# A change to a kernel

A Trainium2 kernel in raw Bass. Each change is traced through the code before it is run; then its result is given, and at the end why.

## The inputs

The reference program's inputs, by name, type and shape:

~~~text
L0_attn_hidden_states: float32 [8, 256, 256]
L0_attn_wq: float32 [256, 2048]
L0_attn_wk: float32 [256, 512]
L0_attn_wv: float32 [256, 512]
L0_attn_wo: float32 [2048, 256]
L0_attn_query_scale: float32 [128]
L0_attn_key_scale: float32 [128]
L0_ffn_Wg: float32 [8, 256, 256]
L0_ffn_Wu: float32 [8, 256, 256]
L0_ffn_Wd: float32 [8, 256, 256]
L0_ffn_Ga: float32 [2, 256, 64]
L0_ffn_Gb: float32 [2, 64, 256]
L0_ffn_Ua: float32 [2, 256, 64]
L0_ffn_Ub: float32 [2, 64, 256]
L0_ffn_Da: float32 [2, 256, 64]
L0_ffn_Db: float32 [2, 64, 256]
L0_ffn_Wr: float32 [256, 8]
L0_ffn_temperature: float32 [1]
L0_c: float32 [8, 256]
L0_wmod: float32 [256, 1536]
~~~

## The kernel

This version passes the check below. Parts that the changes do not touch are left out, as marked.

~~~python
from contextlib import ExitStack
import numpy as np
import concourse.bass as bass
from concourse import mybir
F32 = mybir.dt.float32
F32R = mybir.dt.float32r
ALU = mybir.AluOpType
ACT = mybir.ActivationFunctionType
AX_X = mybir.AxisListType.X
P = 128
B, S, E = 8, 256, 256
H, KV, D = 16, 4, 128
# ... lines 13 to 15 left out
NE, F, R, NL = 8, 256, 64, 2
TT = S // P
KT = E // P
NT = B * TT
SLOTS = H // 2
QKV = (2 * KV + H) * D
CHUNK = 512
CHUNKS = QKV // CHUNK
CENTER = 1.0 / np.e
LOWER, UPPER = 0.5 - float(np.log(4.0 / 3.0)), 0.5
SCALE = 1.0 / float(np.sqrt(D)) / CAP
ORDER = (NL, NL + 1, *range(NL), *range(NL + 2, NE))
# ... lines 28 to 31 left out
NP = len(PROJ)
ROT = [u for u in PROJ if u[0] != "v"]
NR = len(ROT)
NQ = NR - TT
RING = 4
# ... lines 37 to 45 left out
LATE = NT // 4 - 1
TILES = [(e, n) for e in range(2) for n in range(LATE)] + [(0, LATE), (1, LATE)] + [(e, n) for e in range(2, NE) for n in range(NT // 4)]
FIRST_OF = {e: min(m for m, tile in enumerate(TILES) if tile[0] == e) for e in range(NE)}
LAST_OF = {e: max(m for m, tile in enumerate(TILES) if tile[0] == e) for e in range(NE)}
SLOT_UP = {59: [0], 60: [1], 61: [2], 62: [3], 63: [4], 64: [5, 6], 65: [7]}
SLOT_DOWN = {61: [0], 62: [1], 63: [2], 64: [3], 65: [4, 5]}
NEXT = 4
# ... lines 53 to 64 stand in the diff
    return ROT.index(PROJ[p])
def live(s):
    return 0 <= s < ALL
def units_of(s):
    b, i = divmod(s, SLOTS)
    first = [(0, p) for p in FIRST_PROJ.get(s, ())]
    return first + [(b + later, p) for later, p in SLOT_PROJ[i] if 0 < b + later < B]
def turns_of(s):
    b, i = divmod(s, SLOTS)
    first = [(0, r) for r in FIRST_TURN.get(s, ())]
# ... lines 75 to 105 left out
def down_before(d):
    m, half = divmod(d, 2)
    return max((2 * w + half for w in range(m) if TILES[w][1] == TILES[m][1]), default=None)
def build(nc, a, out):
    ctx = ExitStack()
    at = [-(-nc.sbuf_base // 32) * 32]
    def place(name, shape, dt, offset):
        return nc.alloc_sbuf_tensor_at(name, shape, dt, offset=offset)
    def sb(name, shape, dt=F32):
        offset = at[0]
        at[0] += -(-4 * int(np.prod(shape[1:])) // 32) * 32
        return place(name, shape, dt, offset)
    def ps(name, shape):
        return ctx.enter_context(nc.psum_tensor(name, shape, F32))
    def sem(name):
        return ctx.enter_context(nc.semaphore(name))
    with ctx:
        x_all = sb("x_all", [P, NT, E])
# ... lines 124 to 126 left out
        mv2 = sb("mv2", [P, NT, 2])
        veps2 = sb("veps2", [P, NT])
        rstd2 = sb("rstd2", [P, NT])
        wr = sb("wr", [P, KT, NE])
# ... lines 131 to 137 stand in the diff
        stats = sb("stats", [P, TT, 6])
        mv = sb("mv", [P, TT, 2])
        veps = sb("veps", [P, TT])
# ... lines 141 to 149 left out
        wo_at = at[0]
        wo_hi = sb("wo_hi", [P, H, E], F32R)
# ... lines 152 to 164 left out
        probs_at = at[0]
# ... lines 166 to 169 left out
        y_at = at[0]
# ... lines 171 to 173 left out
        w_at = at[0]
# ... lines 175 to 178 left out
        rows_at = at[0]
        rows = sb("rows", [P, RING, 4, D])
        sq_at = at[0]
# ... lines 182 to 187 left out
        raw_at = at[0]
        raw_e = sb("raw_e", [P, 2, 6, F])
        h2f_at = at[0]
        h2f = [sb(f"h2f{b}", [P, KT, S]) for b in range(4)]
        BLOCK, HALF = 4 * KT * CHUNK, 4 * 6 * F
        raw_p = place("raw_p", [P, CHUNKS, KT, CHUNK], F32, wo_at)
        spare = place("spare", [P, 4, 2 * E], F32, h2f_at)
        h2f += [place(f"h2f{b}", [P, KT, S], F32, raw_at + HALF + (b - 4) * BLOCK // 2) for b in (4, 5)]
        h2f += [place("h2f6", [P, KT, S], F32, w_at + 4 * BLOCK + HALF), place("h2f7", [P, KT, S], F32, probs_at)]
        h2_hi = [place(f"h2_hi{n}", [P, KT, 2 * S], F32R, w_at + n * BLOCK) for n in range(4)]
        h2_lo = [place(f"h2_lo{n}", [P, KT, 2 * S], F32R, w_at + (CHUNKS + n) * BLOCK) for n in range(4)]
        we_hi = [place("we_hi0", [P, 6, F], F32R, k_at[0]), place("we_hi1", [P, 6, F], F32R, w_at + 4 * BLOCK)]
        we_lo = [place("we_lo0", [P, 6, F], F32R, k_at[0] + HALF), place("we_lo1", [P, 6, F], F32R, w_at + (CHUNKS + 4) * BLOCK)]
        silu = place("silu", [P, 2, 2 * S], F32, prod_at)
        mid = place("mid", [P, 2, 2 * S], F32, prod_at + 4 * 4 * S)
# ... lines 203 to 214 stand in the diff
        raw_o = raw_e[:].rearrange("p a m f -> p (a m f)").rearrange("p (r k n) -> p r k n", r=RAW_RING, k=KT)
        def raw_w(c):
            kind, n = LOADS[c]
            return raw_p[:, n] if kind == "w" else raw_o[:, n % RAW_RING]
        wmod_sb = x_all[:, TT:TT + 6 * KT, :].rearrange("p (k j) e -> p k (j e)", k=KT)
        grow, gabs, gsgn, gfin = (spare[0:B, n, :] for n in range(4))
        gates_dram = nc.dram_tensor("gate_rows_dram", (B, 2 * E), F32, kind="Internal").ap()
# ... lines 222 to 226 left out
        ps_g = [ps_proj[:, 0, :], ps_s[:, 0, :]]
        ps_u = [ps_proj[:, 1, :], ps_s[:, 1, :]]
        ps_d = [ps_turn[:, 1, :], ps_o[:]]
# ... lines 230 to 239 left out
        out_done = sem("out_done")
# ... lines 241 to 247 left out
        gates_b_in = sem("gates_b_in")
# ... lines 249 to 269 left out
        rope_turned = sem("rope_turned")
# ... lines 271 to 296 left out
        h2_split = sem("h2_split")
        small_in = sem("small_in")
        logits_ready = sem("logits_ready")
        logits_read = sem("logits_read")
        router_act = sem("router_act")
        router = sem("router")
        low_ready = sem("low_ready")
        we_added = sem("we_added")
        we_hi_done = sem("we_hi_done")
        we_split = sem("we_split")
        gu_ready = sem("gu_ready")
        silu_done = sem("silu_done")
        smooth_done = sem("smooth_done")
        mid_done = sem("mid_done")
        mid_hi_done = sem("mid_hi_done")
# ... lines 312 to 318 stand in the diff
        def _(sp):
            sp.dma_start(wmod_sb[:, :, 0:2 * E], a["wmod"][:, :, 0:2 * E]).then_inc(wmod_in[0], 16)
            for c in range(2):
                sp.dma_start(raw_w(c), a["wqkv"][:, LOADS[c][1]]).then_inc(raw_in[c], 16)
            sp.dma_start(ident[:], a["ident"]).then_inc(ident_in, 16)
            sp.dma_start(cs[:], a["cs"]).then_inc(cs_in, 16)
            for c in range(2, CHUNKS):
                sp.dma_start(raw_w(c), a["wqkv"][:, LOADS[c][1]]).then_inc(raw_in[c], 16)
                if c == 3:
                    sp.dma_start(wmod_sb[:, :, 2 * E:], a["wmod"][:, :, 2 * E:]).then_inc(wmod_in[1], 16)
            for c in range(CHUNKS, CHUNKS + RAW_RING):
                sp.dma_start(raw_w(c), a["wo"][:, LOADS[c][1]]).then_inc(raw_in[c], 16)
            sp.wait_ge(mod_rows, 1)
            sp.dma_start(x_all[:, TT:NT, :], a["x"][:, TT:NT, :]).then_inc(x_in[1], 16)
            sp.dma_start(wr[:], a["wr"]).then_inc(small_in, 16)
            sp.dma_start(tri[:], a["tri"]).then_inc(small_in, 16)
            sp.dma_start(temp[:], a["temp"]).then_inc(small_in, 16)
            sp.wait_ge(w_lo_done, CHUNKS + 1)
            sp.dma_start(raw_w(CHUNKS + RAW_RING), a["wo"][:, RAW_RING]).then_inc(raw_in[CHUNKS + RAW_RING], 16)
            sp.wait_ge(gate_rows, 5)
            sp.dma_start(gates_dram, gfin).then_inc(gates_out, 16)
            sp.wait_ge(gates_out, 16)
            def gate(b):
                sp.dma_start(gates_a[:, b % 2, :], gates_dram[b, 0:E].unsqueeze(0).broadcast_to([P, E])).then_inc(gates_in[b % 2], 16)
            def expert(e):
                sp.dma_start(raw_e[:, e % 2], a["we"][:, e]).then_inc(expert_in[e % 2], 16)
            gate(0)
            gate(1)
            sp.wait_ge(w_lo_done, len(LOADS))
            expert(0)
            for b in range(2, B):
# ... lines 350 to 355 stand in the diff
            sp.wait_ge(y_ready, B)
            sp.dma_start(lowA[:], a["lowA"]).then_inc(low_in, 16)
            sp.dma_start(lowB[:], a["lowB"]).then_inc(low_in, 16)
            sp.dma_start(gates_b[:], gates_dram[:, E:2 * E].unsqueeze(0).broadcast_to([P, B, E])).then_inc(gates_b_in, 16)
# ... lines 360 to 369 stand in the diff
                pe.matmul(dst, hi, w_h, start=first, stop=False, skip_group_check=True)
                pe.matmul(dst, hi, w_l, start=False, stop=False, skip_group_check=True)
                return pe.matmul(dst, lo, w_h, start=False, stop=last, skip_group_check=True)
            def modulation_columns(dst, blocks):
                for j, block_of in enumerate(blocks):
                    for et in range(KT):
                        for k in range(KT):
                            at = block_of * E + et * P
                            mm = pe.matmul(dst[:, (2 * j + et) * B:(2 * j + et + 1) * B], wmod_sb[:, k, at:at + P],
                                           scT[:, k, :], start=(j == 0 and et == 0 and k == 0), stop=(k == KT - 1),
                                           skip_group_check=True)
                mm.then_inc(mod_cols, 1)
            def bank_free(n, bank):
# ... lines 383 to 390 left out
                elif kind == "l":
                    pe.wait_ge(logits_read, of[0] + 1)
# ... lines 393 to 398 left out
            def turn_h(b):
# ... lines 400 to 404 left out
                for k in range(KT):
                    for t in range(TT):
                        mm = pe.transpose(ps_turn[:, bank, k * S + t * P:k * S + (t + 1) * P], xn[:, t, k * P:(k + 1) * P], ident[:])
                mm.then_inc(h_turned, 1)
            def turn_rows(b, r):
# ... lines 410 to 412 left out
                for i in range(4):
                    mm = pe.transpose(ps_turn[:, bank, i * P:(i + 1) * P], rows[:, (NR * b + r) % RING, i, :], ident[:])
                mm.then_inc(rope_turned, 1)
            def turn_o(s):
# ... lines 417 to 419 left out
                for t in range(TT):
                    for h in range(2):
                        mm = pe.transpose(ps_turn[:, bank, (2 * t + h) * P:(2 * t + h + 1) * P], o_rows[:, t, h, :], ident[:])
                mm.then_inc(o_turned, 1)
            def project(b, p):
# ... lines 425 to 436 left out
                for k in range(KT):
                    mm = three(ps_proj[:, u % 2, :], h_hi[:, k, t * P:(t + 1) * P], h_lo[:, k, t * P:(t + 1) * P],
                               w_hi[:, c, k, :], w_lo[:, c, k, :], k == 0, k == KT - 1)
                mm.then_inc(proj_ready, 1)
            def scores(s):
# ... lines 442 to 447 left out
                for t in range(TT):
                    q = slice(2 * pair, 2 * pair + 2)
                    mm = three(ps_s[:, t, :], kT_hi[b % 2][:, t, g, :], kT_lo[b % 2][:, t, g, :],
# ... lines 451 to 453 left out
            def weighted(s, t):
# ... lines 455 to 462 left out
                for h in range(2):
                    for k in range(TT):
                        at = (2 * k + h) * S + t * P
                        mm = pe.matmul(ps_o[:, h * (D + 1):(h + 1) * (D + 1)], probs[:, s % 2, at:at + P],
# ... lines 467 to 469 left out
            def out_proj(s):
# ... lines 471 to 476 left out
                for t in range(TT):
                    for h in range(2):
                        mm = three(ps_y[:, t * E:(t + 1) * E], oT_hi[:, t, h, :], oT_lo[:, t, h, :],
# ... lines 480 to 483 left out
            def turn_h2(b):
# ... lines 485 to 487 left out
                for k in range(KT):
                    for t in range(TT):
                        mm = pe.transpose(ps_turn[:, bank, k * S + t * P:k * S + (t + 1) * P], xn[:, t, k * P:(k + 1) * P], ident[:])
                mm.then_inc(h2_turned, 1)
            def router_logits(b):
# ... lines 493 to 496 left out
                for t in range(TT):
                    for k in range(KT):
                        mm = pe.matmul(ps_turn[:, bank, t * NE:(t + 1) * NE], h2f[b][:, k, t * P:(t + 1) * P], wr[:, k, :],
                                       start=(t == 0 and k == 0), stop=(k == KT - 1), skip_group_check=True)
                mm.then_inc(logits_ready, 1)
            def up(g):
# ... lines 503 to 506 left out
                if e == 0:
                    pe.wait_ge(h2_split, 1 + max(BATCH_OF_H2.index(b) for b in (2 * n, 2 * n + 1)))
                pair = up_pair(g)
                if (was := last_with(up_pair, g)) is not None:
                    pe.wait_ge(mid_done, was + 1)
                elif pair == 0:
                    pe.wait_ge(rotated, NR * B)
                else:
                    pe.wait_ge(exp_done, ALL)
                for dst, w0 in ((ps_g[pair], 0), (ps_u[pair], 2)):
                    for k in range(KT):
                        mm = three(dst, we_hi[e % 2][:, w0 + k, f * P:(f + 1) * P], we_lo[e % 2][:, w0 + k, f * P:(f + 1) * P],
                                   h2_hi[n][:, k, :], h2_lo[n][:, k, :], k == 0, k == KT - 1)
                    mm.then_inc(gu_ready, 1)
            def down(d):
                m, half = divmod(d, 2)
                e, n = TILES[m]
                bank = down_bank(d)
                pe.wait_ge(we_split, 3 * e + 3)
                pe.wait_ge(mid_split, 2 * m + 2)
                if (was := last_with(down_bank, d)) is not None:
                    pe.wait_ge(acc_done, 2 * was + 2)
                elif bank == 0:
                    bank_free(len(TURN_LIST), 1)
                else:
# ... lines 532 to 540 stand in the diff
                if i == 0:
                    pe.wait_ge(low_in, 32)
                    pe.wait_ge(y_gated, B)
                elif i == 1:
# ... lines 545 to 547 left out
                for k in range(KT):
                    mm = pe.matmul((ps_y[:], ps_turn[:, 0, :])[i % 2][:, k * F:(k + 1) * F], lowA[:, e, m3, k * P:(k + 1) * P],
                                   lowB[:, e, m3, :], start=(k == 0), stop=True, skip_group_check=True)
                mm.then_inc(low_ready, 1)
# ... lines 552 to 597 left out
            for j, block_of in enumerate((2, 5)):
                for k in range(KT):
                    mm = pe.matmul(ps_y[0:B, j * E:(j + 1) * E], scT[:, k, :],
# ... lines 601 to 622 left out
        def _(act):
# ... lines 624 to 629 left out
            def split_w(c):
                kind, n = LOADS[c]
                dst = w_hi[:, n] if kind == "w" else wo_hi[:, 4 * n:4 * n + 4, :].rearrange("p (k h) e -> p k (h e)", k=KT)
# ... lines 633 to 665 left out
            def k_head(b, r):
# ... lines 667 to 672 left out
                act.activation(kT_hi[b % 2][:, r], ps_turn[:, bank, :].rearrange("p (h q) -> p h q", h=KV), ACT.Copy,
                               scale=kcol[:, 0:1]).then_inc(k_hi, 1)
# ... lines 675 to 711 left out
            def split_e(e, m3):
                sl = slice(2 * m3, 2 * m3 + 2)
                if e in LOW:
                    act.wait_ge(we_added, 3 * LOW[e] + m3 + 1)
                else:
                    act.wait_ge(expert_in[e % 2], 16 * (e // 2 + 1))
                if e == 0:
                    act.wait_ge(pv_ready, TT * SLOTS * (B - 1))
                elif e == 1:
                    act.wait_ge(proj_ready, NP * B)
                elif m3 < 2:
                    act.wait_ge(gu_ready, 4 * LAST_OF[e - 2] + 4)
                else:
                    act.wait_ge(down_ready, 2 * LAST_OF[e - 2] + 2)
                act.activation(we_hi[e % 2][:, sl, :], raw_e[:, e % 2, sl, :], ACT.Copy).then_inc(we_hi_done, 1)
            def gate_of(g):
                f, pair = g % 2, up_pair(g)
                act.wait_ge(gu_ready, 2 * g + 1)
                if g >= 2:
                    act.wait_ge(mid_done, g - 1)
                if g < SMOOTH:
                    act.activation(silu[:, f, :], ps_g[pair], ACT.Tanh, scale=0.5).then_inc(silu_done, 1)
                else:
                    act.activation(silu[:, f, :], ps_g[pair], ACT.Silu).then_inc(silu_done, 1)
            def mid_head(g):
                m, f = divmod(g, 2)
                act.wait_ge(mid_done, g + 1)
# ... lines 739 to 753 stand in the diff
                    soft(s)
                if live(s - 2):
                    o_head(s - 2)
# ... lines 757 to 760 left out
                for bb, p in units[:1]:
                    square(bb, p)
                for bb, r in turns[:1]:
                    turned(bb, r)
                for bb, p in units[1:]:
                    square(bb, p)
                for bb, r in turns[1:]:
                    turned(bb, r)
                for g in SLOT_UP.get(s, ())[:1]:
                    gate_of(g)
                if (b2 := second(s, 5)) is not None:
# ... lines 772 to 774 left out
                for b2 in SLOT_H2.get(s, ()):
                    h2_head(b2)
                for e, m3 in SLOT_EXPERT.get(s, ()):
                    split_e(e, m3)
                for g in SLOT_UP.get(s, ())[:1]:
# ... lines 780 to 788 stand in the diff
            def columns(n, src):
                cols = src[:, 0:4 * B].rearrange("p (j b) -> p b j", b=B)
                act.wait_ge(mod_cols, n + 1)
# ... lines 792 to 805 left out
            for m in range(NEXT, len(TILES)):
                gate_of(2 * m)
                if m == NEXT + 1:
                    h2_head(B - 1)
                gate_of(2 * m + 1)
                if m == NEXT:
                    modulate2(B - 1)
                mid_head(2 * m)
# ... lines 814 to 823 stand in the diff
                dve.wait_ge(x_in[0] if b == 0 else x_in[1], 16)
                if b:
                    dve.wait_ge(ln_rstd, b)
                for t in range(TT):
                    dve.bn_stats(stats[:, t, :], x_all[:, TT * b + t, :]).then_inc(ln_dve, 1)
# ... lines 829 to 833 left out
            def norm_rows(b):
# ... lines 835 to 839 left out
                for t in range(TT):
                    dve.tensor_scalar(xn[:, t, :], x_all[:, TT * b + t, :], mv[:, t, 0:1], rstd[:, t:t + 1],
                                      ALU.subtract, ALU.mult).then_inc(ln_done, 1)
# ... lines 843 to 851 left out
            def rotate(b, p):
# ... lines 853 to 856 left out
                src = ps_proj[:, (NP * b + p) % 2, :].rearrange("p (h d) -> p h d", h=4).unsqueeze(1).broadcast_to([P, 2, 4, D])
# ... lines 858 to 872 left out
            def turned_tail(b, r):
                kind, g, t = ROT[r]
                bank = bank_of(("r", b, r))
                src = ps_turn[:, bank, :].rearrange("p (h q) -> p h q", h=4)
                if kind == "k":
                    dve.wait_ge(k_hi, TT * b + r + 1)
                    dve.scalar_tensor_tensor(kT_lo[b % 2][:, r], src, kcol[:, 0:1], kT_hi[b % 2][:, r],
                                             ALU.mult, ALU.subtract).then_inc(k_split, 1)
                else:
                    q = slice(t * P, (t + 1) * P)
                    dve.wait_ge(q_hi, NQ * b + r - TT + 1)
                    dve.tensor_tensor(qT_lo[g % 2][:, :, q], src, qT_hi[g % 2][:, :, q], ALU.subtract).then_inc(q_split, 1)
            def normalise(s, t):
                o = ps_o[:, 0:2 * (D + 1)].rearrange("p (h d) -> p h d", h=2)
                dve.wait_ge(pv_ready, TT * s + t + 1)
                dve.reciprocal(rden[:, t, :], o[:, :, D]).then_inc(rden_done, 1)
# ... lines 889 to 891 left out
                dve.tensor_tensor(o_rows[:, t], o[:, :, 0:D], rden[:, t, :].unsqueeze(2).broadcast_to([P, 2, D]),
                                  ALU.mult).then_inc(o_rows_ready, 1)
            def o_tail(s):
                bank = bank_of(("o", s))
# ... lines 896 to 906 stand in the diff
                dve.wait_ge(x_updated, b + 1)
                for t in range(TT):
                    dve.bn_stats(stats2[:, t, :], x_all[:, TT * b + t, :]).then_inc(x2_stats, 1)
# ... lines 910 to 913 left out
            def gate_values():
                dve.wait_ge(gate_rows, 1)
                dve.scalar_tensor_tensor(gabs, grow, -1.0, grow, ALU.mult, ALU.max).then_inc(gate_rows, 1)
                dve.tensor_scalar(gsgn, grow, 0.0, 2.0, ALU.is_ge, ALU.mult).then_inc(gate_rows, 1)
                dve.wait_ge(gate_rows, 3)
                dve.tensor_scalar(gsgn, gsgn, -1.0, None, ALU.add).then_inc(gate_rows, 1)
                dve.wait_ge(gate_rows, 4)
                dve.scalar_tensor_tensor(gfin, gabs, 0.25, gsgn, ALU.max, ALU.mult).then_inc(gate_rows, 1)
            def second_rows(b):
                dve.wait_ge(ln2_rstd, b + 1)
                dve.wait_ge(h_turned, min(b + 3, B))
                for t in range(TT):
                    tt = TT * b + t
                    dve.tensor_scalar(xn[:, t, :], x_all[:, tt, :], mv2[:, tt, 0:1], rstd2[:, tt:tt + 1],
                                      ALU.subtract, ALU.mult).then_inc(ln2_done, 1)
            def read_logits(b):
                bank = bank_of(("l", b))
                dve.wait_ge(logits_ready, b + 1)
                dve.tensor_copy(r_log[:, TT * b:TT * b + TT, :],
                                ps_turn[:, bank, 0:TT * NE].rearrange("p (t e) -> p t e", e=NE)).then_inc(logits_read, 1)
            def h2_tail(b):
                cols = slice(b % 2 * S, (b % 2 + 1) * S)
                dve.wait_ge(h2_hi_done, 1 + BATCH_OF_H2.index(b))
                dve.tensor_tensor(h2_lo[b // 2][:, :, cols], h2f[b][:], h2_hi[b // 2][:, :, cols], ALU.subtract).then_inc(h2_split, 1)
            def fold(i):
                low, m3 = divmod(i, 3)
                e = [of for of, n in LOW.items() if n == low][0]
                sl = slice(2 * m3, 2 * m3 + 2)
                dve.wait_ge(expert_in[e % 2], 16 * (e // 2 + 1))
# ... lines 943 to 953 stand in the diff
                dve.wait_ge(silu_done, g + 1)
                if g >= 2:
                    dve.wait_ge(mid_split, g - 1)
                if g < SMOOTH:
                    dve.scalar_tensor_tensor(mid[:, f, :], silu[:, f, :], 1.0, ps_g[pair], ALU.add, ALU.mult).then_inc(smooth_done, 1)
                    dve.wait_ge(smooth_done, g + 1)
                    dve.tensor_tensor(mid[:, f, :], ps_u[pair], mid[:, f, :], ALU.mult).then_inc(mid_done, 1)
                else:
                    dve.tensor_tensor(mid[:, f, :], ps_u[pair], silu[:, f, :], ALU.mult).then_inc(mid_done, 1)
            def mid_tail(g):
                m, f = divmod(g, 2)
                dve.wait_ge(mid_hi_done, g + 1)
                if g < SMOOTH:
                    dve.scalar_tensor_tensor(mid_lo[:, m % 2, f, :], mid[:, f, :], 0.5, mid_hi[:, m % 2, f, :],
                                             ALU.mult, ALU.subtract).then_inc(mid_split, 1)
                else:
                    dve.tensor_tensor(mid_lo[:, m % 2, f, :], mid[:, f, :], mid_hi[:, m % 2, f, :], ALU.subtract).then_inc(mid_split, 1)
            def accumulate(d):
# ... lines 972 to 1053 stand in the diff
                    o_tail(s - 2)
                for bb, p in pending:
                    inverse(bb, p)
                if live(s - 1):
                    normalise(s - 1, 1)
                for bb, p in units[:1]:
                    rotate(bb, p)
                for bb, r in turns[:1]:
                    turned_tail(bb, r)
                for bb, p in units[:1]:
                    inverse(bb, p)
                for bb, p in units[1:]:
# ... lines 1066 to 1071 stand in the diff
                    norm_rows(b + 1)
                if (b2 := second(s, 4)) is not None:
                    second_rows(b2)
                if (b2 := second(s, 6)) is not None:
# ... lines 1076 to 1080 left out
                for c in SLOT_SPLIT.get(s, ()):
                    split_w(c)
                for g in SLOT_UP.get(s, ())[:1]:
# ... lines 1084 to 1097 stand in the diff
                return units[1:]
            norm_stats(0)
            norm_rows(0)
            dve.wait_ge(qks_in, 16)
            dve.scalar_tensor_tensor(kcol[:], qks[:, 0:1], SCALE, qks[:, 1:2], ALU.mult, ALU.mult).then_inc(prologue_done, 1)
# ... lines 1103 to 1106 left out
            split_w(1)
            pending = []
            for s in range(FIRST, LAST + 1):
# ... lines 1110 to 1115 stand in the diff
                product(2 * m)
                if m == NEXT:
                    second_rows(B - 1)
                product(2 * m + 1)
                mid_tail(2 * m)
                mid_tail(2 * m + 1)
                if m == NEXT + 1:
                    h2_tail(B - 1)
# ... lines 1124 to 1141 stand in the diff
                pool.wait_ge(ln_dve, 4 * b + 4)
                if b:
                    pool.wait_ge(ln_done, 2 * b)
                pool.tensor_tensor(veps[:], mv[:, :, 1], powers[:, 8:8 + TT], ALU.add).then_inc(veps_done, 1)
                pool.wait_ge(veps_done, b + 1)
                pool.tensor_tensor(rstd[:], veps[:], powers[:, 4:4 + TT], ALU.pow).then_inc(ln_rstd, 1)
            def inv_std2(b):
                part = slice(TT * b, TT * b + TT)
                pool.wait_ge(x2_aggr, TT * b + TT)
                pool.tensor_tensor(veps2[:, part], mv2[:, part, 1], powers[:, 8:8 + TT], ALU.add).then_inc(ln2_veps, 1)
                pool.wait_ge(ln2_veps, b + 1)
                pool.tensor_tensor(rstd2[:, part], veps2[:, part], powers[:, 4:4 + TT], ALU.pow).then_inc(ln2_rstd, 1)
            def norm_of(b, p):
# ... lines 1155 to 1162 left out
                pool.tensor_tensor(roote[:, n % 2, :], root[:, n % 2, :], powers[:, 12:16], ALU.add).then_inc(eps_added, 1)
            def unit_rows(b, p):
# ... lines 1165 to 1170 left out
                pool.tensor_tensor(whole, whole, turned, ALU.add).then_inc(rot_sum, 1)
                pool.wait_ge(rot_sum, n + 1)
                pool.wait_ge(rnorm_ready, n + 1)
                if n >= RING:
                    pool.wait_ge(rope_turned, n + 1 - RING)
                pool.tensor_tensor(rows[:, n % RING], prod[:, n % 2, 0], rnorm[:, n % 2, :].unsqueeze(2).broadcast_to([P, 4, D]),
                                   ALU.mult).then_inc(rows_ready, 1)
            def apply_mask(s):
                cross = [probs[:, s % 2, at:at + 2 * S].rearrange("p (h q) -> p h q", h=2) for at in (0, 2 * S)]
                pool.wait_ge(exp_done, s + 1)
                late, early = cross[0][:, :, P:S], cross[1][:, :, 0:P]
                pool.affine_select(late, late, pattern=[[0, 2], [-1, P]], base=0, channel_multiplier=1,
# ... lines 1183 to 1188 stand in the diff
                if i == 1 and 0 <= b < B - 1:
                    inv_std(b + 1)
                if (b2 := second(s, 4)) is not None:
                    inv_std2(b2)
                for bb, p in pending:
                    unit_rows(bb, p)
                if live(s):
                    apply_mask(s)
                for bb, p in units[:1]:
                    norm_of(bb, p)
# ... lines 1199 to 1204 stand in the diff
            pool.wait_ge(powers_in, 16)
            inv_std(0)
            pending = []
# ... lines 1208 to 1213 stand in the diff
    ang = np.outer(np.arange(S, dtype=np.float32), inv_freq).astype(np.float32)
    ang = np.concatenate([ang, ang], axis=-1)
    cos, sin = np.cos(ang).astype(np.float32), np.sin(ang).astype(np.float32)
    sin[:, half:] *= -1.0
    powers = np.empty((P, 16), np.float32)
    powers[:, :4], powers[:, 4:8], powers[:, 8:12], powers[:, 12:] = 0.5, -0.5, LN_EPS, EPS
    number = np.array(ORDER)
    tri = np.ascontiguousarray(np.broadcast_to((number[None, :] < number[:, None]).astype(np.float32), (P, NE, NE)))
    return {
        "cs": np.ascontiguousarray(np.stack([cos, sin], axis=1).reshape(TT, P, 2, D).transpose(1, 0, 2, 3)),
        "powers": powers, "tri": tri, "ident": np.eye(P, dtype=np.float32),
# ... lines 1225 to 1256 left out
~~~

## The check

Each version is built for the chip and then run in the instruction-level simulator with its race detector on. The run must end, and the outputs must be finite and agree with the reference within bounds. A version can fail by a data race, a semaphore race, a deadlock, NaN or inf, wrong values, a read of memory that it has not written, or a refusal by the build. The simulator fills memory that was never written with NaN and refuses most reads of bytes that still belong to an earlier tile.

## Change 1, to the kernel above

~~~diff
--- before.py
+++ after.py
@@ -53,12 +53,14 @@
 SMOOTH = 14
 SLOT_H2 = {56: [0], 57: [1], 59: [2, 4], 60: [3, 5], 63: [6]}
 SLOT_EXPERT = {57: [(0, 0)], 58: [(0, 1)], 60: [(0, 2)], 62: [(1, 0), (1, 1)], 63: [(1, 2)]}
-SLOT_ROUTE = {59: [0], 60: [1, 2]}
-LATE_ROUTE = {NEXT + 1: [0], NEXT + 2: [1, 2]}
-LOW_STEPS = {NEXT + 1: [0], NEXT + 2: [1, 2], NEXT + 4: [3], NEXT + 5: [4, 5]}
-EXPERT_STEPS = {FIRST_OF[e] - 1 if e == 2 else FIRST_OF[e] - 2: [e] for e in range(2, NE)}
-TOKENS = (slice(0, 4 * LATE), slice(4 * LATE, NT))
-STEPS = 28
+ROUTE_FROM = {g: 16 * g + 24 for g in range(LATE)}
+SLOT_ROUTE = {ROUTE_FROM[g] + at: (g, n) for g in range(LATE) for n, at in enumerate((0, 2, 4, 5, 6))}
+SLOT_ROUTE_EXP = {ROUTE_FROM[g] + at: (g, n) for g in range(LATE) for n, at in enumerate((1, 3))}
+LATE_ROUTE = {NEXT + 1: [0], NEXT + 2: [1, 2, 3, 4]}
+LOW_STEPS = {NEXT + 1: [0, 1], NEXT + 2: [2], NEXT + 4: [3], NEXT + 5: [4, 5]}
+EXPERT_STEPS = {FIRST_OF[e] - 2: [(e, 0), (e, 1), (e, 2)] for e in range(3, NE)}
+EXPERT_STEPS |= {FIRST_OF[2] - 2: [(2, 0), (2, 1)], FIRST_OF[2] - 1: [(2, 2)]}
+STEPS = 27
 BATCH_OF_H2 = [b for s in sorted(SLOT_H2) for b in SLOT_H2[s]] + [B - 1]
 SHARED = 60
 def rot_of(p):
@@ -131,7 +133,8 @@
         temp = sb("temp", [P, 1])
         tri = sb("tri", [P, NE, NE])
         r_log = sb("r_log", [P, NT, NE])
-        r_fb = sb("r_fb", [P, NT, NE])
+        r_a, r_b, r_c, r_w, r_fb = (sb(f"r_{v}", [P, 4, NE]) for v in ("a", "b", "c", "w", "fb"))
+        r_s = sb("r_s", [P, 8, 4])
         r_wf = sb("r_wf", [P, NT, NE])
         kcol = sb("kcol", [P, 1])
         stats2 = sb("stats2", [P, TT, 6])
@@ -203,12 +206,9 @@
         mid_hi = place("mid_hi", [P, 2, 2, 2 * S], F32R, rows_at)
         mid_lo = place("mid_lo", [P, 2, 2, 2 * S], F32R, sq_at)
         acc = [place(f"acc{n}", [P, 4, E], F32, offset) for n, offset in enumerate((hf_at, qT_at, qT_at + 4 * 4 * E, k_at[1]))]
-        r_at = w_at + (CHUNKS + 4) * BLOCK + HALF
-        r_a, r_b, r_c, r_w = (place(f"r_{v}", [P, NT, NE], F32, r_at + n * 4 * NT * NE) for n, v in enumerate("abcw"))
-        EARLY = 4 * LATE
-        r_gt = [place("r_gt0", [P, EARLY, NE, NE], F32, rows_at + BLOCK), place("r_gt1", [P, 4, NE, NE], F32, probs_at + BLOCK)]
-        r_eq = [place("r_eq0", [P, EARLY, NE, NE], F32, sq_at + BLOCK), place("r_eq1", [P, 4, NE, NE], F32, probs_at + BLOCK + 1024)]
-        r_s = [place("r_s0", [P, 8, NT], F32, y_at), place("r_s1", [P, 8, NT], F32, probs_at + BLOCK + 2048)]
+        r_gt = [place(f"r_gt{n}", [P, 4, NE, NE], F32, offset) for n, offset in enumerate((raw_at + 10240, h2f_at, probs_at + BLOCK))]
+        r_eq = [place(f"r_eq{n}", [P, 4, NE, NE], F32, offset + 1024) for n, offset in enumerate((raw_at + 10240, h2f_at, probs_at + BLOCK))]
+        part = place("part", [P, 2, E], F32, h2f_at + 2048)
         lowA = place("lowA", [R, NL, 3, E], F32, wo_at)
         lowB = place("lowB", [R, NL, 3, E], F32, wo_at + 4 * NL * 3 * E)
         gates_b = place("gates_b", [P, B, E], F32, wo_at + 4 * H * E)
@@ -312,7 +312,9 @@
         mid_split = sem("mid_split")
         down_ready = sem("down_ready")
         acc_done = sem("acc_done")
-        final_mul = sem("final_mul")
+        last_ready = sem("last_ready")
+        base_mul = sem("base_mul")
+        base_done = sem("base_done")
         final_add = sem("final_add")
         block = ctx.enter_context(nc.Block())
         @block.sync
@@ -350,6 +352,7 @@
                 sp.wait_ge(y_gated, b - 1)
                 gate(b)
             sp.wait_ge(h2_split, 1 + max(BATCH_OF_H2.index(b) for b in (4, 5)))
+            sp.wait_ge(router, 2 * STEPS)
             expert(1)
             sp.wait_ge(we_split, 3)
             expert(2)
@@ -360,10 +363,13 @@
             for e in range(3, NE):
                 sp.wait_ge(we_split, 3 * (e - 1))
                 expert(e)
-            for n in range(4):
-                sp.wait_ge(final_add, n + 1)
+            for n in range(LATE):
+                sp.wait_ge(final_add, 4 * n + 4)
                 sp.dma_start(out[:, 4 * n:4 * n + 4, :], acc[n][:]).then_inc(out_done, 16)
-            sp.wait_ge(out_done, 64)
+            for at_t in range(4):
+                sp.wait_ge(final_add, 4 * LATE + at_t + 1)
+                sp.dma_start(out[:, 4 * LATE + at_t, :], acc[LATE][:, at_t, :]).then_inc(out_done, 16)
+            sp.wait_ge(out_done, 16 * (LATE + 4))
         @block.tensor
         def _(pe):
             def three(dst, hi, lo, w_h, w_l, first, last):
@@ -532,9 +538,15 @@
                     pe.wait_ge(o_rows_ready, TT * ALL)
                 for t in range(2):
                     at_t = slice((2 * half + t) * P, (2 * half + t + 1) * P)
+                    dst = ps_d[bank][:, t * E:(t + 1) * E]
+                    if d == 2 * len(TILES) - 1 and t == 1:
+                        mm.then_inc(last_ready, 1)
+                        pe.wait_ge(mid_done, d)
+                        dst = ps_g[1][:, 0:E]
                     for f in range(2):
-                        mm = three(ps_d[bank][:, t * E:(t + 1) * E], mid_hi[:, m % 2, f, at_t], mid_lo[:, m % 2, f, at_t],
-                                   we_hi[e % 2][:, 4 + f, :], we_lo[e % 2][:, 4 + f, :], t == 0 and f == 0, f == 1)
+                        mm = three(dst, mid_hi[:, m % 2, f, at_t], mid_lo[:, m % 2, f, at_t],
+                                   we_hi[e % 2][:, 4 + f, :], we_lo[e % 2][:, 4 + f, :],
+                                   f == 0 and (t == 0 or d == 2 * len(TILES) - 1), f == 1)
                 mm.then_inc(down_ready, 1)
             def low_rank(i):
                 e, m3 = divmod(i, 3)
@@ -739,15 +751,14 @@
                 if m >= 2:
                     act.wait_ge(down_ready, 2 * m - 2)
                 act.activation(mid_hi[:, m % 2, f, :], mid[:, f, :], ACT.Copy, scale=0.5 if g < SMOOTH else 1.0).then_inc(mid_hi_done, 1)
-            def route(part, stage):
-                tt, base = TOKENS[part], STEPS * part
+            def route(g, stage):
                 if stage == 0:
-                    act.wait_ge(router, base + 3)
-                    act.activation(r_b[:, tt, :], r_a[:, tt, :], ACT.Exp, scale=-1.0).then_inc(router_act, 1)
-                else:
-                    act.wait_ge(router, base + 9)
-                    act.activation(r_w[:, tt, :], r_c[:, tt, :], ACT.Exp, scale=-1.0 / 0.1).then_inc(router_act, 1)
-                    act.activation(r_fb[:, tt, :], r_c[:, tt, :], ACT.Exp, scale=-1.0 / 0.3).then_inc(router_act, 1)
+                    act.wait_ge(router, STEPS * g + 2)
+                    act.activation(r_b[:], r_a[:], ACT.Exp, scale=-1.0).then_inc(router_act, 1)
+                else:
+                    act.wait_ge(router, STEPS * g + 8)
+                    act.activation(r_w[:], r_c[:], ACT.Exp, scale=-1.0 / 0.1).then_inc(router_act, 1)
+                    act.activation(r_fb[:], r_c[:], ACT.Exp, scale=-1.0 / 0.3).then_inc(router_act, 1)
             def slot(s):
                 units, turns = units_of(s), turns_of(s)
                 if live(s):
@@ -780,9 +791,8 @@
                     mid_head(g)
                 for c in SLOT_SPLIT.get(s, ()):
                     split_w(c)
-                for stage in SLOT_ROUTE.get(s, ()):
-                    if stage < 2:
-                        route(0, stage)
+                if s in SLOT_ROUTE_EXP:
+                    route(*SLOT_ROUTE_EXP[s])
                 for g in SLOT_UP.get(s, ())[1:]:
                     gate_of(g)
                     mid_head(g)
@@ -814,10 +824,9 @@
                 mid_head(2 * m + 1)
                 for stage in LATE_ROUTE.get(m, ()):
                     if stage < 2:
-                        route(1, stage)
-                for e in EXPERT_STEPS.get(m, ()):
-                    for m3 in range(3):
-                        split_e(e, m3)
+                        route(LATE, stage)
+                for e, m3 in EXPERT_STEPS.get(m, ()):
+                    split_e(e, m3)
         @block.vector
         def _(dve):
             def norm_stats(b):
@@ -896,11 +905,12 @@
                 dve.wait_ge(o_hi, s + 1)
                 dve.tensor_tensor(oT_lo[:].rearrange("p t h q -> p (t h q)"), ps_turn[:, bank, :],
                                   oT_hi[:].rearrange("p t h q -> p (t h q)"), ALU.subtract).then_inc(o_split, 1)
-            def residual(b):
+            def gate_y(b):
                 dve.wait_ge(gates_in[b % 2], 16 * (b // 2 + 1))
                 dve.wait_ge(y_ready, b + 1)
                 ga = gates_a[:, b % 2, :].unsqueeze(1).broadcast_to([P, TT, E])
                 dve.tensor_tensor(ygated[:], ps_y[:].rearrange("p (t e) -> p t e", t=TT), ga, ALU.mult).then_inc(y_gated, 1)
+            def residual(b):
                 dve.wait_ge(y_gated, b + 1)
                 xb = x_all[:, TT * b:TT * b + TT, :]
                 dve.tensor_tensor(xb, xb, ygated[:], ALU.add).then_inc(x_updated, 1)
@@ -943,11 +953,6 @@
                 dve.wait_ge(low_ready, i + 1)
                 dve.tensor_tensor(raw_e[:, e % 2, sl, :], (ps_y[:], ps_turn[:, 0, :])[i % 2].rearrange("p (k f) -> p k f", k=2),
                                   raw_e[:, e % 2, sl, :], ALU.add).then_inc(we_added, 1)
-            def split_e(e, m3):
-                sl = slice(2 * m3, 2 * m3 + 2)
-                dve.wait_ge(we_hi_done, 3 * e + m3 + 1)
-                dve.tensor_tensor(we_lo[e % 2][:, sl, :], raw_e[:, e % 2, sl, :], we_hi[e % 2][:, sl, :],
-                                  ALU.subtract).then_inc(we_split, 1)
             def product(g):
                 f, pair = g % 2, up_pair(g)
                 dve.wait_ge(gu_ready, 2 * g + 2)
@@ -972,82 +977,81 @@
                 m, half = divmod(d, 2)
                 e, n = TILES[m]
                 bank = down_bank(d)
-                dve.wait_ge(down_ready, d + 1)
-                dve.wait_ge(router, STEPS * (2 if n == LATE else 1))
+                dve.wait_ge(down_ready, d + 1) if d < 2 * len(TILES) - 1 else dve.wait_ge(last_ready, 1)
+                dve.wait_ge(router, STEPS * (n + 1))
+                if e == NE - 1:
+                    dve.wait_ge(base_done, 2 * n + half + 1)
                 for t in range(2):
                     at_t = 2 * half + t
                     w = r_wf[:, 4 * n + at_t, e:e + 1]
                     src = ps_d[bank][:, t * E:(t + 1) * E]
-                    if (was := down_before(d)) is None:
+                    if e == NE - 1:
+                        if d == 2 * len(TILES) - 1 and t == 1:
+                            src = ps_g[1][:, 0:E]
+                            dve.wait_ge(down_ready, d + 1)
+                        dve.scalar_tensor_tensor(part[:, t, :], src, w, gates_b[:, 2 * n + half, :], ALU.mult, ALU.mult).then_inc(acc_done, 1)
+                        dve.wait_ge(acc_done, 2 * d + t + 1)
+                        dve.tensor_tensor(acc[n][:, at_t, :], acc[n][:, at_t, :], part[:, t, :], ALU.add).then_inc(final_add, 1)
+                    elif (was := down_before(d)) is None:
                         dve.tensor_scalar(acc[n][:, at_t, :], src, w, None, ALU.mult).then_inc(acc_done, 1)
                     else:
                         dve.wait_ge(acc_done, 2 * was + t + 1)
                         dve.scalar_tensor_tensor(acc[n][:, at_t, :], src, w, acc[n][:, at_t, :], ALU.mult, ALU.add).then_inc(acc_done, 1)
-            def finish(n):
-                dve.wait_ge(acc_done, 4 * (len(TILES) - 3 + n))
-                dve.wait_ge(gates_b_in, 16)
-                for bb in range(2):
-                    sl = slice(2 * bb, 2 * bb + 2)
-                    gb = gates_b[:, 2 * n + bb, :].unsqueeze(1).broadcast_to([P, TT, E])
-                    dve.tensor_tensor(acc[n][:, sl, :], acc[n][:, sl, :], gb, ALU.mult).then_inc(final_mul, 1)
-                dve.wait_ge(final_mul, 2 * n + 2)
-                dve.tensor_tensor(acc[n][:], acc[n][:], x_all[:, 4 * n:4 * n + 4, :], ALU.add).then_inc(final_add, 1)
             count = [0]
-            def route(part, stage):
-                tt = TOKENS[part]
-                width = tt.stop - tt.start
-                gt, eq, sums = r_gt[part], r_eq[part], r_s[part][:, :, tt]
-                ra, rb, rc, rw, rf, wf = (r[:, tt, :] for r in (r_a, r_b, r_c, r_w, r_fb, r_wf))
+            def route(g, stage):
+                gt, eq = r_gt[max(g - 1, 0)], r_eq[max(g - 1, 0)]
+                logits, wf = r_log[:, 4 * g:4 * g + 4, :], r_wf[:, 4 * g:4 * g + 4, :]
                 def step(instruction):
                     count[0] += 1
                     instruction.then_inc(router, 1)
                     dve.wait_ge(router, count[0])
                 def per_tile(v):
-                    return sums[:, v, :].unsqueeze(2).broadcast_to([P, width, NE])
+                    return r_s[:, v, :].unsqueeze(2).broadcast_to([P, 4, NE])
+                fb_j = r_fb[:].unsqueeze(2).broadcast_to([P, 4, NE, NE])
+                fb_e = r_fb[:].unsqueeze(3).broadcast_to([P, 4, NE, NE])
                 if stage == 0:
                     dve.wait_ge(small_in, 48)
-                    dve.wait_ge(logits_read, (tt.stop + 1) // TT)
-                    step(dve.reciprocal(sums[:, 0, 0:1], temp[:]))
-                    step(dve.tensor_scalar(rc, r_log[:, tt, :], sums[:, 0, 0:1], None, ALU.mult))
-                    step(dve.tensor_scalar(ra, rc, -80.0, None, ALU.max))
+                    dve.wait_ge(logits_read, 2 * g + 2)
+                    step(dve.reciprocal(r_s[:, 0, 0:1], temp[:]))
+                    step(dve.tensor_scalar(r_a[:], logits, r_s[:, 0, 0:1], -80.0, ALU.mult, ALU.max))
                 elif stage == 1:
-                    dve.wait_ge(router_act, 3 * part + 1)
-                    step(dve.tensor_scalar(rc, rb, 1.0, None, ALU.add))
-                    step(dve.reciprocal(ra, rc))
-                    step(dve.tensor_scalar(rb, ra, -CENTER, None, ALU.add))
-                    step(dve.scalar_tensor_tensor(rc, rb, -1.0, rb, ALU.mult, ALU.max))
-                    step(dve.tensor_scalar(rb, ra, LOWER, None, ALU.is_ge))
-                    step(dve.scalar_tensor_tensor(wf, ra, UPPER, rb, ALU.is_le, ALU.mult))
-                else:
-                    dve.wait_ge(router_act, 3 * part + 3)
-                    step(dve.tensor_tensor(rb, rw, wf, ALU.mult))
-                    step(dve.tensor_reduce(sums[:, 1, :], rb, AX_X, ALU.add))
-                    step(dve.tensor_scalar(sums[:, 2, :], sums[:, 1, :], 1e-8, None, ALU.is_lt))
-                    fb_j = rf.unsqueeze(2).broadcast_to([P, width, NE, NE])
-                    fb_e = rf.unsqueeze(3).broadcast_to([P, width, NE, NE])
-                    if part == 0:
-                        dve.wait_ge(rope_turned, NR * B)
+                    dve.wait_ge(router_act, 3 * g + 1)
+                    step(dve.tensor_scalar(r_c[:], r_b[:], 1.0, None, ALU.add))
+                    step(dve.reciprocal(r_a[:], r_c[:]))
+                    step(dve.tensor_scalar(r_b[:], r_a[:], -CENTER, None, ALU.add))
+                    step(dve.scalar_tensor_tensor(r_c[:], r_b[:], -1.0, r_b[:], ALU.mult, ALU.max))
+                    step(dve.tensor_scalar(r_b[:], r_a[:], LOWER, None, ALU.is_ge))
+                    step(dve.scalar_tensor_tensor(wf, r_a[:], UPPER, r_b[:], ALU.is_le, ALU.mult))
+                elif stage == 2:
+                    dve.wait_ge(router_act, 3 * g + 3)
+                    step(dve.tensor_tensor(r_b[:], r_w[:], wf, ALU.mult))
+                    step(dve.tensor_reduce(r_s[:, 1, :], r_b[:], AX_X, ALU.add))
+                    step(dve.tensor_scalar(r_s[:, 2, :], r_s[:, 1, :], 1e-8, None, ALU.is_lt))
+                    if g == 2:
+                        dve.wait_ge(h2_split, 1)
                     step(dve.tensor_tensor(gt[:], fb_j, fb_e, ALU.is_gt))
                     step(dve.tensor_tensor(eq[:], fb_j, fb_e, ALU.is_equal))
-                    step(dve.tensor_tensor(eq[:], eq[:], tri[:].unsqueeze(1).broadcast_to([P, width, NE, NE]), ALU.mult))
+                elif stage == 3:
+                    step(dve.tensor_tensor(eq[:], eq[:], tri[:].unsqueeze(1).broadcast_to([P, 4, NE, NE]), ALU.mult))
                     step(dve.tensor_tensor(gt[:], gt[:], eq[:], ALU.add))
-                    step(dve.tensor_reduce(ra, gt[:], AX_X, ALU.add))
-                    step(dve.scalar_tensor_tensor(rc, ra, 1.5, rf, ALU.is_lt, ALU.mult))
-                    step(dve.tensor_reduce(sums[:, 3, :], rc, AX_X, ALU.add))
-                    step(dve.tensor_scalar(sums[:, 4, :], sums[:, 3, :], 1e-8, None, ALU.max))
-                    step(dve.reciprocal(sums[:, 5, :], sums[:, 4, :]))
-                    step(dve.tensor_tensor(sums[:, 6, :], sums[:, 5, :], sums[:, 2, :], ALU.mult))
-                    step(dve.tensor_tensor(ra, rc, per_tile(6), ALU.mult))
-                    step(dve.tensor_tensor(rc, ra, rb, ALU.add))
-                    step(dve.tensor_reduce(sums[:, 1, :], rc, AX_X, ALU.add))
-                    step(dve.tensor_scalar(sums[:, 3, :], sums[:, 1, :], 1e-8, None, ALU.max))
-                    step(dve.reciprocal(sums[:, 4, :], sums[:, 3, :]))
-                    step(dve.tensor_tensor(wf, rc, per_tile(4), ALU.mult))
+                    step(dve.tensor_reduce(r_a[:], gt[:], AX_X, ALU.add))
+                    step(dve.scalar_tensor_tensor(r_c[:], r_a[:], 1.5, r_fb[:], ALU.is_lt, ALU.mult))
+                    step(dve.tensor_reduce(r_s[:, 3, :], r_c[:], AX_X, ALU.add))
+                    step(dve.tensor_scalar(r_s[:, 4, :], r_s[:, 3, :], 1e-8, None, ALU.max))
+                else:
+                    step(dve.reciprocal(r_s[:, 5, :], r_s[:, 4, :]))
+                    step(dve.tensor_tensor(r_s[:, 6, :], r_s[:, 5, :], r_s[:, 2, :], ALU.mult))
+                    step(dve.tensor_tensor(r_a[:], r_c[:], per_tile(6), ALU.mult))
+                    step(dve.tensor_tensor(r_c[:], r_a[:], r_b[:], ALU.add))
+                    step(dve.tensor_reduce(r_s[:, 1, :], r_c[:], AX_X, ALU.add))
+                    step(dve.tensor_scalar(r_s[:, 3, :], r_s[:, 1, :], 1e-8, None, ALU.max))
+                    step(dve.reciprocal(r_s[:, 4, :], r_s[:, 3, :]))
+                    step(dve.tensor_tensor(wf, r_c[:], per_tile(4), ALU.mult))
             def slot(s, pending):
                 b, i = divmod(s, SLOTS)
                 units, turns = units_of(s), turns_of(s)
                 if i == 2 and 1 <= b <= B:
-                    residual(b - 1)
+                    gate_y(b - 1)
                 if live(s - 1):
                     normalise(s - 1, 0)
                 if live(s - 2):
@@ -1066,6 +1070,8 @@
                     rotate(bb, p)
                 for bb, r in turns[1:]:
                     turned_tail(bb, r)
+                if i == 2 and 1 <= b <= B:
+                    residual(b - 1)
                 if i == 0 and 0 <= b < B - 1:
                     norm_stats(b + 1)
                 if i == 1 and 0 <= b < B - 1:
@@ -1084,14 +1090,12 @@
                     product(g)
                 for b2 in SLOT_H2.get(s, ()):
                     h2_tail(b2)
-                for e, m3 in SLOT_EXPERT.get(s, ()):
-                    split_e(e, m3)
                 for g in SLOT_UP.get(s, ())[:1]:
                     mid_tail(g)
                 for d in SLOT_DOWN.get(s, ()):
                     accumulate(d)
-                for stage in SLOT_ROUTE.get(s, ()):
-                    route(0, stage)
+                if s in SLOT_ROUTE:
+                    route(*SLOT_ROUTE[s])
                 for g in SLOT_UP.get(s, ())[1:]:
                     product(g)
                     mid_tail(g)
@@ -1110,6 +1114,7 @@
                 pending = slot(s, pending)
                 if s == 4:
                     gate_values()
+            gate_y(B - 1)
             residual(B - 1)
             aggregate(B - 1)
             for m in range(NEXT, len(TILES)):
@@ -1124,18 +1129,12 @@
                     read_logits(B - 1)
                 accumulate(2 * m - 2)
                 accumulate(2 * m - 1)
-                if (n := m - 1 - (len(TILES) - 4)) >= 0:
-                    finish(n)
-                for stage in LATE_ROUTE.get(m, ()):
-                    route(1, stage)
                 for i in LOW_STEPS.get(m, ()):
                     fold(i)
-                for e in EXPERT_STEPS.get(m, ()):
-                    for m3 in range(3):
-                        split_e(e, m3)
+                for stage in LATE_ROUTE.get(m, ()):
+                    route(LATE, stage)
             accumulate(2 * len(TILES) - 2)
             accumulate(2 * len(TILES) - 1)
-            finish(3)
         @block.gpsimd
         def _(pool):
             def inv_std(b):
@@ -1183,6 +1182,22 @@
                                    compare_op=ALU.is_ge, fill=zero).then_inc(masked, 1)
                 pool.affine_select(early, early, pattern=[[0, 2], [1, P]], base=0, channel_multiplier=-1,
                                    compare_op=ALU.is_ge, fill=zero).then_inc(masked, 1)
+            def split_e(e, m3):
+                sl = slice(2 * m3, 2 * m3 + 2)
+                pool.wait_ge(we_hi_done, 3 * e + m3 + 1)
+                pool.tensor_tensor(we_lo[e % 2][:, sl, :], raw_e[:, e % 2, sl, :], we_hi[e % 2][:, sl, :],
+                                   ALU.subtract).then_inc(we_split, 1)
+            def rest_of_output(n):
+                m = len(TILES) - 8 + n
+                pool.wait_ge(acc_done, 4 * m + 4)
+                pool.wait_ge(gates_b_in, 16)
+                for half in range(2):
+                    sl = slice(2 * half, 2 * half + 2)
+                    gb = gates_b[:, 2 * n + half, :].unsqueeze(1).broadcast_to([P, TT, E])
+                    pool.tensor_tensor(acc[n][:, sl, :], acc[n][:, sl, :], gb, ALU.mult).then_inc(base_mul, 1)
+                    pool.wait_ge(base_mul, 2 * n + half + 1)
+                    pool.tensor_tensor(acc[n][:, sl, :], acc[n][:, sl, :], x_all[:, 4 * n + 2 * half:4 * n + 2 * half + 2, :],
+                                       ALU.add).then_inc(base_done, 1)
             def slot(s, pending):
                 b, i = divmod(s, SLOTS)
                 units = units_of(s)
@@ -1199,6 +1214,8 @@
                     unit_rows(bb, p)
                 for bb, p in units[1:]:
                     norm_of(bb, p)
+                for e, m3 in SLOT_EXPERT.get(s, ()):
+                    split_e(e, m3)
                 return units[1:]
             pool.memset(probs[:, 0, 0:P], 0.0).then_inc(zeroed, 1)
             zero = pool.to_reg(0.0)
@@ -1208,6 +1225,11 @@
             for s in range(FIRST, LAST + 1):
                 pending = slot(s, pending)
             inv_std2(B - 1)
+            for m in range(NEXT, len(TILES)):
+                for e, m3 in EXPERT_STEPS.get(m, ()):
+                    split_e(e, m3)
+            for n in range(4):
+                rest_of_output(n)
 def tables():
     half = D // 2
     inv_freq = (np.float32(1.0) / np.float32(10000.0) ** (np.arange(half, dtype=np.float32) / np.float32(half))).astype(np.float32)
~~~

### Trace

1. Hunks in order.
   - Schedule tables: three early router groups, five DVE stages, `STEPS = 27`, expert splits timed per third.
   - SBUF: `r_a..r_fb`, `r_s` become small allocations; `r_gt`/`r_eq` move to `raw_at + 10240`, `h2f_at`, `probs_at + BLOCK`; `part` is new at `h2f_at + 2048`.
   - Semaphores: `final_mul` leaves; `last_ready`, `base_mul`, `base_done` come.
   - SP: `expert(1)` gains a router wait; output leaves in 3 + 4 DMAs.
   - PE: the last `down` puts its second half in `ps_g[1]`.
   - ACT: `route(g, stage)`, per-third `split_e`.
   - DVE: `residual` divided, `split_e` and `finish` removed, `accumulate` handles the last expert, `route` rewritten.
   - Pool: `split_e`, `rest_of_output`.

2. Tile numbers. NT = 16, LATE = 3. TILES holds (0,0..2), (1,0..2), (0,3), (1,3), then experts 2 to 7 with four each: 32 tiles. FIRST_OF[2] = 8, FIRST_OF[3] = 12, LAST_OF[0] = 6. Thus `EXPERT_STEPS` is 6: (2,0),(2,1); 7: (2,2); then 10, 14, 18, 22, 26.

3. Router count: does 27 agree? Stage 0 has 2 steps, stage 1 has 6 (total 8), stage 2 has 5 (13), stage 3 has 6 (19), stage 4 has 8 (27). ACT waits `STEPS * g + 2` and `STEPS * g + 8`, exactly the ends of stages 0 and 1. DVE waits `router_act` 3g+1 and 3g+3, matching ACT's one and two increments. The constants agree.

4. Router slots. Group 0 runs on DVE at 24, 26, 28, 29, 30 and on ACT at 25, 27; group 1 at 40 to 46; group 2 at 56 to 62. Could stage 0 wait on a `read_logits` that DVE issues later? Group 0 needs `logits_read` 2, hence batch 1, whose `gate_y` is at slot 18 (b = 2, i = 2). The branches print `second(s, 4)` and `second(s, 6)`, so batch 1 lies about slot 22, before 24. The line issuing `read_logits` is left out; the spacing is the same for batches 3 and 5. `accumulate(4)` at slot 65 needs 81, reached at slot 62.

5. Shared `r_*` buffers between groups. ACT overwrites `r_w` and `r_fb` for group g only after router 27g+8, while every DVE step waits for its own completion, so group g-1's reads are over. DVE rewrites `r_a`, `r_c` after the waits on `router_act`. No overlap remains.

6. `r_gt[0]` bytes. `raw_e` is 2 × 6144 = 12288 bytes; gt and eq take 10240 to 12288, the tail of half 1. `h2f[4]` is 6144 to 8192 and `h2f[5]` is 8192 to 10240, so neither is touched. An earlier user is the wo ring slot 2 (8192 to 12288), split by ACT and DVE for the output projection; its exact slot is in `SLOT_SPLIT`, left out, but the split weights feed `out_proj`, far before slot 28. The later user is `expert(1)`, and `sp.wait_ge(router, 2 * STEPS)` = 54 waits for groups 0 and 1, the only ones with index `max(g - 1, 0)` = 0.

7. `r_gt[1]` is on `h2f[0]`, 2048 bytes. Group 2 writes at slot 60 after `dve.wait_ge(h2_split, 1)`. BATCH_OF_H2 begins with 0, so that increment is DVE's own `h2_tail(0)`, which waited on ACT's `h2_hi_done`; PE's read was joined through `logits_ready`. `part` occupies `h2f[1]`, dead since `h2_tail(1)` at slot 57. `r_gt[2]` keeps the old place in probs. Since nothing sits in `rows_at` or `sq_at` any more, the dropped `rope_turned` wait has no job.

8. Late group. Stage 0 at m = 5, stages 1 to 4 at m = 6. At m = 5 ACT does stage 0 exp (router 83); at m = 6 ACT waits router 89, which DVE's stage 1 sets, then DVE stage 2 waits `router_act` 12. Neither waits on something behind itself: ACT's `split_e(2,0)` comes after `route`, and DVE's `fold(2)` precedes it. `accumulate(12)` at m = 7 needs 108, reached at m = 6.

9. `fold(1)` now runs at m = 5. It needs `low_rank(1)` on PE; that loop and the i = 1 wait are left out. Bank 0 of `ps_turn` must be free, and DVE's `read_logits(B - 1)` stands before `fold` in the loop. DVE has no later duty that a low-rank product visibly waits for.

10. Pool `split_e`. It waits `we_hi_done` 3e+m3+1; ACT issues in e, m3 order and takes the buffer-free waits: `gu_ready` 28 for e = 2, m3 < 2, and `down_ready` 14 for m3 = 2. The matmuls that read `we_hi` also read `we_lo`, so Pool inherits the order. `expert(e)` waits `we_split`, now Pool's completion, and Pool follows ACT. Operands are all SBUF, so Pool's lack of a PSUM port does not matter; the Trainium skill does not say whether Pool refuses an F32R output. Core k works its own partitions, and the inputs come across engines with a semaphore, so the inter-core hazard (GPSIMD Engine Reference) does not arise.

11. `gate_y`/`residual`. `residual` still waits `y_gated` b+1. For b = 8 i = 2 would be slot 66; the tail calls do batch 7 once. `gate_y(b)` overwrites `ygated` after the earlier `x_updated` was waited in `aggregate`.

12. `rest_of_output(n)`: m = 24 + n, expert 6; `acc_done` 4m+4 = 100, 104, 108, 112. Each tile gives 4 increments. DVE at expert 7 begins at d = 56 after 112 increments, so Pool never needs one that waits on `base_done`: no cycle. Between Pool's multiply and add, `base_mul` is waited. `accumulate` waits `base_done` 2n+half+1, covering exactly its two rows; `gates_b` arrival passes through Pool. Arithmetic: x + gate·sum of 0..6, plus src·w·gate; the batch 2n+half is right.

13. `part` reuse. d = 57, t = 0 rewrites `part[:, 0]` read by the add at d = 56, t = 0. After that add DVE issued the t = 1 product and waited its `acc_done`. VectorE is a strict FIFO (PSUM page), so the add is over. The same interleaving holds for t = 1. The product-to-add read is covered by `acc_done` 2d+t+1.

14. Last `down`, d = 63. `pe.wait_ge(mid_done, d)` is 63 of 64: could g = 63 still be read from `ps_g[1]`? `pe.wait_ge(mid_split, 2 * m + 2)` = 64 came first, and `mid_split` 64 follows `mid_done` 64, which follows ACT's read. So both pairs are free. `mm.then_inc(last_ready, 1)` hits the final t = 0 product. DVE reads `ps_d[bank]` while PE writes another bank, so no collision. `start` is true for f = 0 in the new bank, clearing its bits. DVE waits `down_ready` 64 before t = 1.

15. SP counts: `final_add` 4, 8, 12, then 13 to 16; `out_done` 16 × 7 = 112. All are met.

16. Space: router buffers grow by about 256 bytes; the total cannot be formed. Semaphores grow by two.

17. Weighing: no fault found. The riskiest new access is the last `down` writing `ps_g[1]`, closed by the `mid_split` wait of 64. What stays open is the hidden low-rank loop on PE and F32R on Pool. The forecast is a pass.

Verdict before the run: it passes the check (chance of passing: 80 in 100).

### Result

The version passed the check. It also gave the right result on a Trainium2 chip.

## Why change 1 passed

A near version deadlocked:

~~~text
DeadlockException: Deadlock detected!
simulate(): machine quiescent with 29 timeline(s) still parked — deadlock:
  core 0 I-10478: parked on SemWait { wait: SyncWait { sync_type: semaphore, id: 196, ant_name: Some("down_ready"), wait_mode: sem_ge_imm, wait_value: Some(59), wait_reg: None }, receive_overhead_ns: 11 }
  core 0 I-11778: parked on SemWait { wait: SyncWait { sync_type: semaphore, id: 96, ant_name: Some("barrier_Pool_Activation_PE_DVE_SP_gather"), wait_mode: sem_ge_imm, wait_value: Some(4), wait_reg: None }, receive_overhead_ns: 8 }
[cut]
~~~

From that version to this one:

~~~diff
--- before.py
+++ after.py
@@ -316,5 +316,4 @@
         base_mul = sem("base_mul")
         base_done = sem("base_done")
-        part_done = sem("part_done")
         final_add = sem("final_add")
         block = ctx.enter_context(nc.Block())
@@ -991,7 +990,6 @@
                             src = ps_g[1][:, 0:E]
                             dve.wait_ge(down_ready, d + 1)
-                        number = 4 * n + at_t
-                        dve.scalar_tensor_tensor(part[:, t, :], src, w, gates_b[:, 2 * n + half, :], ALU.mult, ALU.mult).then_inc(part_done, 1)
-                        dve.wait_ge(part_done, number + 1)
+                        dve.scalar_tensor_tensor(part[:, t, :], src, w, gates_b[:, 2 * n + half, :], ALU.mult, ALU.mult).then_inc(acc_done, 1)
+                        dve.wait_ge(acc_done, 2 * d + t + 1)
                         dve.tensor_tensor(acc[n][:, at_t, :], acc[n][:, at_t, :], part[:, t, :], ALU.add).then_inc(final_add, 1)
                     elif (was := down_before(d)) is None:
~~~

The easiest place to break was the count on `acc_done`. PE may refill a down bank only after `pe.wait_ge(acc_done, 2 * was + 2)`, a line that the change leaves alone. It assumes that every `accumulate(d)` adds two to `acc_done`.

The new branch for `e == NE - 1` still makes that true: each product ends in `.then_inc(acc_done, 1)`, and `dve.wait_ge(acc_done, 2 * d + t + 1)` orders the add into `acc` after it. Experts 0 to 6 fill 28 tiles, hence 28 × 4 = 112. After d = 56 the count is 114, after d = 57 it is 116.

The near version sent these increments to `part_done`, so `acc_done` stopped at 112. With `ps_d` holding two banks, `down(57)` needs 2 × 55 + 2 = 112 and runs, but `down(58)` needs 2 × 56 + 2 = 114 and never starts. `accumulate(58)` on DVE waits for `down_ready` 59, which is the value in the message. The body of `down_bank` is left out, so the pairing 58 with 56 is likely; the number 59 fits it exactly. The printed part of the message, which is cut, does not show PE's own parked wait. The rule comes from the code: a wait that no increments can reach parks forever.

This version also gave the right result on the chip.

The trace in hindsight. The forecast was right. Steps 12 and 13 came nearest, with "Each tile gives 4 increments" and the wait on 2d+t+1, but no step quoted PE's `acc_done` wait on the reused down bank, so the place that breaks most easily was not closed by name.

Step 7 is false in "nothing sits in `rows_at` or `sq_at` any more": `mid_hi` and `mid_lo` are placed there. Only the router tables left. Step 11 names the wrong function: the printed `dve.wait_ge(x_updated, b + 1)` stands in `residual`, not in `aggregate`; its conclusion holds, because `residual(b - 1)` is issued before `gate_y(b)`.

Steps 4, 6, 9 and 11 rested partly on left-out lines. The result settles the open doubts that the builder accepts an F32R output on Pool and that the earlier `fold(1)` makes no deadlock.

To carry over. When an instruction that signals a semaphore is rewritten for some loop trips, find every engine's wait on that semaphore and recount the last trips, including unchanged waits that free a PSUM bank for reuse.
